# A change to a kernel

A Trainium2 kernel in raw Bass. Each change is traced through the code before it is run; then its result is given, and at the end why.

## The inputs

From the reference program:

~~~python
kernel_name = 'mk_gnn_preln_d4_gnn_r16_f4b2e1'
~~~

The reference program's inputs, by name, type and shape:

~~~text
x: float32 [6250, 128]
src: int32 [200000]
dst: int32 [200000]
edge_attr_16: float32 [200000, 16]
edge_type_8: int32 [200000]
L0_gnn_W_l: float32 [128, 128]
L0_gnn_b_l: float32 [128]
L0_gnn_W_r: float32 [128, 128]
L1_gnn_coeff: float32 [8, 2]
L1_gnn_W: float32 [3, 128, 128]
L1_gnn_h_bias: float32 [128]
L1_gnn_loop_weight: float32 [128, 128]
L2_gnn_Wq: float32 [128, 128]
L2_gnn_bq: float32 [128]
L2_gnn_Wk: float32 [128, 128]
L2_gnn_bk: float32 [128]
L2_gnn_Wv: float32 [128, 128]
L2_gnn_bv: float32 [128]
L2_gnn_We: float32 [16, 128]
L2_gnn_Wskip: float32 [128, 128]
L2_gnn_bskip: float32 [128]
L2_gnn_Wbeta: float32 [384, 1]
~~~

## The kernel

This version passes the check below. Parts that the changes do not touch are left out, as marked.

~~~python
import concourse.bass as bass
from concourse import mybir
from concourse.alu_op_type import AluOpType as ALU
from contextlib import ExitStack
F32 = mybir.dt.float32
I32 = mybir.dt.int32
U16 = mybir.dt.uint16
BF16 = mybir.dt.bfloat16
F16 = mybir.dt.float16
ACT = mybir.ActivationFunctionType
AX = mybir.AxisListType
ENGINE = mybir.EngineType
P = 128
N, D, E = 6250, 128, 200000
NB = -(-N // P)
# ... lines 16 to 18 left out
EP, EC = P, 1564
EH = EP // 2
# ... lines 21 to 29 stand in the diff
QW = D + QE + HEADS
CQ = EC // 4
K = 16
GC = 4
DEALS = EC // GC
GB = 4
RING = 4
# ... lines 37 to 39 left out
CHUNKS = SPANS * CT
NOWHERE = DEALS * P
LIFT = 1 << 14
LOW = 64
BINS = 64
ATTR = 17
LB = 7
# ... lines 47 to 52 stand in the diff
EVERY = P // LOADS
FIRST = 6
LISTED = (TILES // 4 - 2 - FIRST) // EVERY
# ... lines 56 to 59 left out
        self.eng, self.sem, self.n = eng, sem, 0
    def link(self, ins):
        ins.then_inc(self.sem, 1)
        self.n += 1
        self.eng.wait_ge(self.sem, self.n)
def wide(stat, rows=NB):
# ... lines 66 to 71 left out
        last = nc.vector.bn_stats(moments[:, b, :], src[:, b, :])
# ... lines 73 to 85 left out
        last = nc.vector.tensor_scalar(tmp[:, b, :], src[:, b, :], stat[:, 0, b:b + 1], stat[:, 1, b:b + 1], ALU.subtract, ALU.mult)
# ... lines 87 to 105 left out
def blocks_of(nc, engine, table, first, count, below=NB):
# ... lines 107 to 110 left out
def build(nc, x_in, src_in, dst_in, ea_in, et_in, wl_in, bl_in, wr_in, coeff_in, w1_in, hb_in, loop_in,
          wq_in, bq_in, wk_in, bk_in, wv_in, bv_in, we_in, wskip_in, bskip_in, wbeta_in, out):
    h_tab = nc.dram_tensor("h_tab", (NB * P, D), F32).ap()
    kv_tab = nc.dram_tensor("kv_tab", (NB * P, 2 * D), F32).ap()
    dealt_dst = nc.dram_tensor("dealt_dst", (TRASH * K + TILES * P, WD), BF16).ap()
    staged = nc.dram_tensor("staged", (NOWHERE + P, K * WS), I32).ap()
    by_src = nc.dram_tensor("by_src", (TILES * P, WS), I32).ap()
    by_dst = dealt_dst[TRASH * K:, :]
    listed_dst = nc.dram_tensor("listed_dst", (LISTED, P), I32).ap()
    with ExitStack() as keep:
# ... lines 121 to 126 stand in the diff
        def ranks_of(name, where):
            return (sb(f"chunk_{name}", [P, EC], F32, where), sb(f"slot_{name}", [P, EC], F32, where),
# ... lines 129 to 131 left out
        tmp = sb("tmp", [P, NB, D])
        stat = sb("stat", [P, 4, NB])
        moments = sb("moments", [P, NB, 6])
        ident = sb("ident", [P, P])
        place = sb("place", [P, P])
        minus = sb("minus", [P, P])
        before = sb("before", [P, P], F16)
        blk_dst = sb("blk_dst", [1, TILES], I32)
        blk_src = sb("blk_src", [1, TILES], I32)
# ... lines 141 to 145 left out
        eps = sb("eps", [P, 1])
        trash = sb("trash", [P, RING])
        with ExitStack() as edges:
            ranks_src = ranks_of("src", edges)
            words_src = sb("words_src", [P, EC, 2], F32, edges)
            chunk_row = sb("chunk_row", [P, CHUNKS], I32, edges)
            with ExitStack() as others:
# ... lines 153 to 158 left out
                done_with = rank_phase(nc, x_in, src_in, dst_in, et_in, x, h, tmp, moments, stat, ident, place, minus, before, lane, blk_dst, blk_src,
                                       ends_src, eps, trash, ranks_dst, ranks_src, words_dst, words_src, h_tab, by_dst, staged, first_done,
                                       shift, ends, rises, owner, chunk_no)
                done_with = deal_phase(nc, ranks_dst, shift, words_dst, place, trash, dealt_dst, sent_dst, done_with,
                                       ends, rises, owner, chunk_no, chunk_row)
            with ExitStack() as sums0:
                acc = sb("acc0", [P, NB, D + 1], F32, sums0)
# ... lines 166 to 172 stand in the diff
            of = Weights(nc, sums1)
            flat = tmp[:].rearrange("p b d -> p (b d)")
            scan = [flat[:, n * TILES:(n + 1) * TILES].unsqueeze(2) for n in range(3)]
            relation_phase(nc, acc, x, scan, place, minus, lane, ident, blk_dst, blk_src, by_dst, by_src, listed_dst, h_tab, done_with, coeff_in, of,
                           (w1_in, hb_in, loop_in, wq_in, bq_in, wk_in, bk_in, wv_in, bv_in, we_in, wskip_in, bskip_in, wbeta_in))
            with ExitStack() as heads:
                qtab = sb("qtab", [P, NB, QW], F32, heads)
                skip = tmp
                part = sb("guard_score", [P, 2, NB, HEADS], F32, heads)
                zs = sb("zs", [P, NB], F32, heads)
                project_phase(nc, acc, x, h, tmp, moments, stat, ident, eps, of, scan + [ends_src], code, kv_tab, qtab, skip, zs,
                              by_src, rep_row, rep, part, guard_rows)
                att = acc[:].rearrange("p b c -> p (b c)")[:, 0:NB * (D + HEADS)].rearrange(
# ... lines 186 to 192 stand in the diff
               shift, ends, rises, owner, chunk_no):
    with ExitStack() as own:
        sb = lambda name, shape, dt=F32: own.enter_context(nc.sbuf_tensor(name, list(shape), dt))
        done_with = []
        def sem(name):
            done_with.append(own.enter_context(nc.semaphore(name)))
            return done_with[-1]
# ... lines 200 to 204 left out
        onehot = [sb(f"onehot{s}", [P, EC], F16)[:] for s in range(2)]
        onehot += [after_zero[:, t * EC // 2:(t + 1) * EC // 2].bitcast(F16) for t in range(BINS_AHEAD - 2)]
        room = tmp[:].rearrange("p b d -> p (b d)")
# ... lines 208 to 226 left out
        tile_no = sb("tile_no", [BINS, TILES], F16)
# ... lines 228 to 242 left out
        oh_ready = [sem(f"onehot_ready{s}") for s in range(2)]
# ... lines 244 to 256 left out
        with nc.Block() as block:
# ... lines 258 to 459 left out
            def _(pe):
                pe.wait_ge(consts, 1)
                for turn in range(2):
# ... lines 463 to 508 left out
                        last = nc.tensor.matmul(banks[1][:, c, 0:CQ], last_lift[:], row_eq[:, cut], start=False, stop=True)
# ... lines 510 to 516 stand in the diff
class Fetcher:
    def __init__(self, nc, own, engine, tag, table, width, begin, lists=None, edges=None, room=None):
        self.nc, self.engine, self.table, self.begin, self.width = nc, engine, table, begin, width
        self.lists, self.edges = lists, edges
        if room is None:
            self.listed = [own.enter_context(nc.sbuf_tensor(f"{tag}_listed{n}", [1, P], I32))[:] for n in range(2)]
# ... lines 523 to 526 left out
        self.listed_ready, self.rows_ready = ([own.enter_context(nc.semaphore(f"{tag}_{name}_ready{n}")) for n in range(2)] for name in ("listed", "fetched"))
        self.semaphores = self.listed_ready + self.rows_ready
        self.count = (TILES // 4 - 2 - begin) // EVERY
# ... lines 530 to 534 left out
    def load_list(self, eng, n):
# ... lines 536 to 539 left out
        eng.dma_start(self.listed[n % 2], self.edges[t * P:(t + 1) * P, 0:1].rearrange("r w -> w r"),
                      allow_slow_non_contiguous=True).then_inc(self.listed_ready[n % 2], 16)
    def step(self, eng, q, freed):
        if q < self.begin or q - self.begin >= self.count * EVERY:
            return
        n, first = (q - self.begin) // EVERY, (q - self.begin) % EVERY * LOADS
        if q == self.begin:
            self.load_list(eng, 0)
        if first == 0:
# ... lines 549 to 551 left out
            if n + 1 < self.count:
                self.load_list(eng, n + 1)
        _, rows = self.nc.values_load_multi_w_load_instructions(
            self.listed[n % 2][0:1, first:first + LOADS], engines=(self.engine,), min_val=0, max_val=NB * P - 1,
            skip_runtime_bounds_check_because="the sort writes row numbers below NB * P")
        for r in range(LOADS):
# ... lines 558 to 564 stand in the diff
    with ExitStack() as own:
        sb = lambda name, shape, dt=F32: own.enter_context(nc.sbuf_tensor(f"{tag}_{name}", list(shape), dt))
        sem = lambda name: own.enter_context(nc.semaphore(f"{tag}_{name}"))
        words = [sb(f"words{b}", [P, T16, 3], I32) for b in range(3)]
# ... lines 569 to 584 stand in the diff
                blocks = tiles_of(sorted_edges, T16)
# ... lines 586 to 604 stand in the diff
                        pool.wait_ge(summed, pairs_of(q - RING))
                    k, at = q // Q16, q % Q16 * H
# ... lines 607 to 613 stand in the diff
            @block.vector
            def _(dve):
                def one_hots(q):
                    k, at = q // Q16, q % Q16 * H
                    if q >= RING:
# ... lines 619 to 632 stand in the diff
                    for j in range(H):
                        if j % 2 == 0:
                            dve.wait_ge(summed, pairs_of(q - 1) + j // 2 + 1)
                        if q * H + j > 0:
                            dve.wait_ge(added, q * H + j)
                        a = acc[:, bass.ds(blocks[j], 1), :]
                        nc.vector.tensor_tensor(a, a, sums[q % SUMS][:, j:j + 1, 0:P], ALU.add).then_inc(added, 1)
            @block.tensor
# ... lines 641 to 655 stand in the diff
                        done = nc.tensor.matmul(sums[q % SUMS][:, j, 0:P], of[j], onehot[b][:, j, :],
                                                start=True, stop=True)
                        if j % 2 == 1:
                            done.then_inc(summed, 1)
class Dealer:
    def __init__(self, nc, own, tag, ranks, carried, dt, span, place, table, sent, room=None):
        self.nc, self.carried, self.dt, self.span, self.place, self.table = nc, carried, dt, span, place, table
        self.chunk, self.slot, self.first, self.opened = ranks
        self.ints = 0 if dt == BF16 else 1
        sb = lambda name, shape, dt=F32: own.enter_context(nc.sbuf_tensor(f"{tag}_{name}", list(shape), dt))
        self.semaphores = []
        def sem(name):
            self.semaphores.append(own.enter_context(nc.semaphore(f"{tag}_{name}")))
            return self.semaphores[-1]
# ... lines 670 to 691 left out
        self.moves, table = ps("moves"), ps("table")
        self.places, self.iota = table, table[:, GB * GC * K:GB * GC * K + P]
        self.in_slot = table[:, 0:GB * GC * K].rearrange("p (c k) -> p c k", k=K)
        self.parted, self.framed, self.spread, self.laid = sem("parted"), sem("framed"), sem("spread"), sem("laid")
# ... lines 696 to 705 left out
        iota = self.iota[0:BINS, :].unsqueeze(1).to_broadcast([BINS, n, P])
        of = lambda table, at: table[:, at:at + n].unsqueeze(2).to_broadcast([BINS, n, P])
# ... lines 708 to 721 left out
        at = lo % GB * GC
        in_slot = self.in_slot[:, at:at + n, :]
        to = self.filled[b][:, 0:n, :].rearrange("p c (k w) -> p c k w", k=K)
        for first, last, of in words:
# ... lines 726 to 739 left out
        k, m, at = g // GB % 2, g // self.span % 2, g % self.span * GC
# ... lines 741 to 784 left out
        pair, count = g // 2 % (RING // 2), min(2, DEALS - g)
# ... lines 786 to 798 left out
        self.table = table.rearrange("(r k) w -> r (k w)", k=K)
# ... lines 800 to 804 left out
        self.onehot = [sb16(f"onehot_of{b}", [P, GB, P, GC]) for b in range(2)]
# ... lines 806 to 808 left out
        self.numbered = own.enter_context(nc.semaphore(f"{tag}_numbered"))
        self.semaphores.append(self.numbered)
        words = self.places[:, GB * GC * K:GB * GC * K + P * GC // 2]
        self.words_of_numbers, self.iota16 = words, words.bitcast(BF16).rearrange("p (j c) -> p j c", c=GC)
        self.iota = self.iota16[:, 0:K, 0]
# ... lines 814 to 818 left out
        for to, of, n in ((self.chunk16, self.chunk, EC), (self.first16, self.first, DEALS + 1), (self.opened16, self.opened, DEALS)):
# ... lines 820 to 833 left out
        iota = self.iota16[0:BINS, :, :]
        of = lambda table, at: table[:, at:at + GB].unsqueeze(1).to_broadcast([BINS, P, GB])
# ... lines 836 to 868 left out
        pool.indirect_dma_start(self.table, bass.IndirectOffsetOnAxis(ap=self.rows[:, r:r + 1], axis=0),
                                self.out[r].rearrange("p k w -> p (k w)"), None).then_inc(self.sent[r], 16)
# ... lines 871 to 874 left out
        self.nc, self.ends, self.rises, self.owner, self.chunk_no, self.chunk_row = nc, ends, rises, owner, chunk_no, chunk_row
        sb = lambda name, shape: own.enter_context(nc.sbuf_tensor(f"chunks_{name}", list(shape), F32))
        sem = lambda name: own.enter_context(nc.semaphore(f"chunks_{name}"))
# ... lines 878 to 885 left out
        own = self.owner[:, m * P:m * P + n]
# ... lines 887 to 953 left out
def sum_deal_phase(nc, acc, place, blk, sorted_edges, listed, table, ranks, words_src, ea_in, room, staged, sent, rows_ready, done_with,
                   x, bias, w_raw, wl_in, bl_in, wr_in):
    H, AHEAD, cols, WORDS = G // 2, 2, D + 1, 4
    QUADS = TILES // H
    BATCH = ATTR * GC
    with ExitStack() as own:
        sb = lambda name, shape, dt=F32: own.enter_context(nc.sbuf_tensor(f"l0_{name}", list(shape), dt))
        done_here = []
        def sem(name):
            done_here.append(own.enter_context(nc.semaphore(f"l0_{name}")))
            return done_here[-1]
# ... lines 965 to 967 left out
        words = [sb(f"words{b}", [P, T16, WD], BF16) for b in range(WORDS)]
        index = [sb(f"index{b}", [P, T16, 1], I32) for b in range(WORDS)]
        rows = [sb(f"rows{b}", [P, H, cols]) for b in range(RING)]
        onehot = [sb(f"onehot{b}", [P, H, P]) for b in range(RING)]
        sums = [own.enter_context(nc.psum_tensor(f"l0_sums{b}", [P, H, GAP], F32)) for b in range(2)]
        words_ready = [sem(f"words_ready{b}") for b in range(WORDS)]
        indexed, oh_ready, summed, added, cleared = sem("indexed"), sem("onehot_ready"), sem("pair_summed"), sem("added"), sem("cleared")
        w_loaded = sem("w_loaded")
        pairs_of = lambda q: 2 * (q + 1)
# ... lines 977 to 979 left out
        taken = lambda q: 0 if by_sp.number_at(q) is None else 1
        far_words, far_index = sb("far_words", [P, LISTED, 2], BF16), sb("far_index", [P, LISTED, 1], I32)
        far_loaded, far_indexed, far_stored = sem("far_loaded"), sem("far_indexed"), sem("far_stored")
        Q16 = T16 // H
        with nc.Block() as block:
            @block.sync
            def _(sp):
                blocks = tiles_of(sorted_edges, T16)
# ... lines 988 to 994 left out
                        sp.dma_start(attr[k % 2][part, 0:hi - lo, :], of[:, lo:hi, :]).then_inc(attr_ready[k % 2], 16)
# ... lines 996 to 1002 stand in the diff
                sp.dma_start(far_words[:], sorted_edges.rearrange("(t p) w -> p t w", p=P)[:, far:TILES:4 * EVERY, 0:2]).then_inc(far_loaded, 16)
                attributes(0)
                sp.wait_ge(far_indexed, 1)
                sp.dma_start(listed.rearrange("n p -> p n"), far_index[:].rearrange("p n a -> p (n a)"), allow_slow_non_contiguous=True).then_inc(far_stored, 16)
                for q in range(QUADS):
# ... lines 1008 to 1014 stand in the diff
                    if q % 2 == 1 and q - 1 < DEALS:
                        deal.store(sp, q - 1)
                    if q == 12:
                        sp.dma_start(w_raw[:, 0, :], wl_in).then_inc(w_loaded, 16)
                        sp.dma_start(w_raw[:, 1, :], wr_in).then_inc(w_loaded, 16)
# ... lines 1020 to 1023 left out
            def _(pool):
                for sem in done_with:
                    pool.sem_clear(sem)
                for q in range(QUADS):
                    b = q % RING
                    if q >= RING:
                        pool.wait_ge(summed, pairs_of(q - RING))
                    if q % Q16 == 0:
                        pool.wait_ge(indexed, q // Q16 + 1)
# ... lines 1033 to 1095 left out
            def _(pe):
                pe.wait_ge(cleared, 1)
                gathered = [0] * RING
                for q in range(QUADS):
# ... lines 1100 to 1102 left out
                    pe.wait_ge(oh_ready, q + 1)
                    gathered[b] += H - taken(q)
                    pe.wait_ge(rows_ready[b], 16 * gathered[b])
# ... lines 1106 to 1109 left out
                    for j in range(H):
                        if j % 2 == 0 and q >= 2:
                            pe.wait_ge(added, (q - 2) * H + j + 2)
                        done = nc.tensor.matmul(sums[q % 2][:, j, 0:cols], onehot[b][:, j, :], of[j],
                                                start=True, stop=True)
# ... lines 1115 to 1121 stand in the diff
        def sem(name):
            done_here.append(own.enter_context(nc.semaphore(f"l0n_{name}")))
            return done_here[-1]
        ps = lambda name: own.enter_context(nc.psum_tensor(f"l0n_{name}", [P, LB + 1, P], F32))
# ... lines 1126 to 1130 left out
        taken, turned, copied, product, summed = sem("taken"), sem("turned"), sem("copied"), sem("product"), sem("summed")
        var_ready, root_ready, centred, h_ready, h_stored = sem("var"), sem("root"), sem("centred"), sem("h_ready"), sem("h_stored")
        R = NB // LB
# ... lines 1134 to 1140 stand in the diff
            def _(sp):
                rows = h_tab.rearrange("(r b p) d -> r p b d", b=LB, p=P)
                lists = by_src.rearrange("(t s k) w -> s t (k w)", s=CT, k=K)
                for k in range(CHUNKS):
                    sp.wait_ge(fetch_ready[k % FETCH], 16 * (k // FETCH + 1))
                    m, n = k // CT, span_tiles(k // CT)
                    sp.dma_start(lists[k % CT, m * P:m * P + n], fetched[k % FETCH][0:n]).then_inc(fetch_stored[k % FETCH], 16)
# ... lines 1148 to 1155 left out
                for n in range(FETCH):
                    sp.wait_ge(fetch_stored[n], 16 * (-(-(CHUNKS - n) // FETCH)))
# ... lines 1158 to 1235 left out
class Weights:
    QS, ZS = D + QE + 1 + D, D + QE
    LOADS = 16
    def __init__(self, nc, own):
        self.nc = nc
        sb = lambda name, shape: own.enter_context(nc.sbuf_tensor(f"w_{name}", list(shape), F32))
        sem = lambda name: own.enter_context(nc.semaphore(f"w_{name}"))
# ... lines 1243 to 1250 left out
        sb = lambda name, shape: own.enter_context(self.nc.sbuf_tensor(f"w_{name}", list(shape), F32))
# ... lines 1252 to 1307 left out
def relation_phase(nc, acc, x, scan, place, minus, lane, ident, blk_dst, blk_src, by_dst, by_src, listed_dst, h_tab, done_with, coeff_in, of, weights_in):
    H, AHEAD, WORDS = G // 2, 2, 4
    QUADS, T4 = TILES // H, RING * H
    with ExitStack() as own:
        sb = lambda name, shape, dt=F32: own.enter_context(nc.sbuf_tensor(f"l1_{name}", list(shape), dt))
        sem = lambda name: own.enter_context(nc.semaphore(f"l1_{name}"))
        words = [sb(f"words{b}", [P, T16, WD], BF16) for b in range(WORDS)]
        places = [sb(f"places{b}", [P, T16, 2], I32) for b in range(WORDS)]
# ... lines 1316 to 1320 left out
        onehot = [sb(f"onehot{b}", [P, H, P], BF16) for b in range(RING)]
        weighted = [sb(f"weighted{b}", [P, H, BASES, P]) for b in range(RING)]
        onehot_s = [sb(f"onehot_s{b}", [P, H, P], BF16) for b in range(RING)]
        tile_no = sb("tile_no", [P, TILES, 1])
        power = sb("power", [P, T4, 2], I32)
        mark, found = sb("mark", [P, T4, 1]), sb("found", [P, T4, 1])
        cont, codes = scan[0], scan[1]
        numbers = scan[2].rearrange("p t a -> p (t a)")
        ones = sb("ones", [1, P])
        blk_f = codes.rearrange("p t a -> p (t a)")[0:1, :]
        sums = [own.enter_context(nc.psum_tensor(f"l1_sums{s}", [P, H, GAP], F32)) for s in range(2)]
        pick = own.enter_context(nc.psum_tensor("l1_pick", [P, T4, 32], F32))
        table = own.enter_context(nc.psum_tensor("l1_table", [P, 512], F32))
        iota, iota_s = table[:, 0:P], table[:, P:2 * P]
        coeff_of = table[:, 2 * P:2 * P + RELS * BASES].rearrange("p (r b) -> p b r", b=BASES)
        laid = sem("laid")
        ps_w = own.enter_context(nc.psum_tensor("l1_weights", [P, 512], F32))
        of.scratch(own)
        dready = [sem(f"words_ready{b}") for b in range(WORDS)]
        sready = [sem(f"places_ready{b}") for b in range(WORDS)]
        indexed, weighing, weighed, coeff_loaded = sem("indexed"), sem("weighing"), sem("weighed"), sem("coeff_loaded")
        rows_ready = [sem(f"rows_ready{b}") for b in range(RING)]
        scaled, summed, added, cleared = sem("scaled"), sem("pair_summed"), sem("added"), sem("cleared")
        oh_ready, ohs_ready, picked = sem("onehot_ready"), sem("onehot_s_ready"), sem("picked")
        decoded, links, kept, steps, numbered = sem("decoded"), sem("links"), sem("kept"), sem("steps"), sem("numbered")
        blk_ready, spread_out, read_out = sem("blk_ready"), sem("blocks_spread"), sem("read_out")
        spread = [sums[c // 2][:].rearrange("p (b j) w -> p b (j w)", b=2)[:, c % 2, 0:TILES // 4] for c in range(4)]
        pairs_of = lambda q: 2 * (q + 1)
        freed = lambda q: (summed, pairs_of(q))
        by_sp = Fetcher(nc, own, ENGINE.SP, "l1_sp", h_tab, D, FIRST, lists=listed_dst)
        taken = lambda q: 0 if by_sp.number_at(q) is None else 1
        Q16 = T16 // H
        with nc.Block() as block:
            @block.sync
            def _(sp):
# ... lines 1356 to 1374 stand in the diff
                nc.gpsimd.iota(tile_no[:].rearrange("p t a -> p (t a)"), pattern=[[CODE, TILES]], base=0, channel_multiplier=0,
                               allow_small_or_imprecise_dtypes=True).then_inc(numbered, 1)
                for q in range(QUADS):
                    b = q % RING
                    if q >= RING:
                        pool.wait_ge(summed, pairs_of(q - RING))
                    if q % Q16 == 0:
                        pool.wait_ge(indexed, q // Q16 + 1)
                    pool.nop(nofuse=True)
                    for j in range(H - taken(q)):
                        pool.indirect_dma_start(rows[b][:, j, :], None, h_tab,
                                                bass.IndirectOffsetOnAxis(ap=index[q // Q16 % WORDS][:, q % Q16 * H + j, :], axis=0)).then_inc(rows_ready[b], 16)
                for sem in done_with:
                    pool.sem_clear(sem)
            @block.scalar
            def _(act):
                for q in range(QUADS):
                    b = q % RING
                    if q >= RING:
                        act.wait_ge(summed, pairs_of(q - RING))
# ... lines 1395 to 1403 left out
            def _(dve):
# ... lines 1405 to 1422 left out
                def one_hots(q):
# ... lines 1424 to 1426 left out
                    one_hot(nc, onehot[s][:], iota, words[b][:, at:at + H, 2:3], H).then_inc(oh_ready, 1)
                    if q >= RING:
                        dve.wait_ge(picked, q - RING + 1)
                    if at == 0:
                        dve.wait_ge(sready[b], 16 * (q // Q16 // WORDS + 1))
                    one_hot(nc, onehot_s[s][:], iota_s, places[b][:].bitcast(F32)[:, at:at + H, 1:2], H).then_inc(ohs_ready, 1)
                def add_up(q):
                    blocks = blocks_of(nc, ENGINE.DVE, blk_dst, q * H, H)
                    for j in range(H):
                        if j % 2 == 0:
                            dve.wait_ge(summed, pairs_of(q - 1) + j // 2 + 1)
                        if q * H + j > 0:
                            dve.wait_ge(added, q * H + j)
                        a = acc[:, bass.ds(blocks[j], 1), :]
                        nc.vector.tensor_tensor(a, a, sums[q % 2][:, j:j + 1, :], ALU.add).then_inc(added, 1)
                    if q % 48 == 47 and q // 48 < NB // LB:
# ... lines 1443 to 1454 stand in the diff
                dve.wait_ge(coeff_loaded, 16)
                nc.vector.tensor_copy(table[:, 2 * P:2 * P + RELS * BASES], coeff[:].rearrange("p r b -> p (r b)"))
                nc.vector.tensor_copy(iota, place[:])
                nc.vector.tensor_copy(iota_s, minus[:]).then_inc(laid, 1)
                dve.wait_ge(laid, 1)
# ... lines 1460 to 1471 left out
                dve.wait_ge(numbered, 1)
                for q in range(QUADS):
                    if q % Q16 == 0 and q + 2 * Q16 < QUADS:
                        prepare(q // Q16 + 2)
# ... lines 1476 to 1482 stand in the diff
                    if q == 36:
                        of.vector_multiply(dve, ps_w)
            @block.tensor
            def _(pe):
# ... lines 1487 to 1492 left out
                gathered = [0] * RING
# ... lines 1494 to 1520 left out
    cont, codes, largest, ends_src = scan
# ... lines 1522 to 1525 left out
    for first in range(0, NB, G):
# ... lines 1527 to 1546 left out
        sb = lambda name, shape, dt=F32: own.enter_context(nc.sbuf_tensor(f"l2p_{name}", list(shape), dt))
        sem = lambda name: own.enter_context(nc.semaphore(f"l2p_{name}"))
# ... lines 1549 to 1554 left out
        turned, copied, product, summed = sem("turned"), sem("copied"), sem("product"), sem("summed")
# ... lines 1556 to 1684 left out
def attend_phase(nc, whole, acc, qtab, h, part, guard_rows, x, skip, ident, place, blk, by_src, kv_tab, moments, stat):
    T2, Q = 2 * G, G // 2
    SCALE = HC ** -0.5
    C = D + HEADS
    with ExitStack() as own:
        sb = lambda name, shape, dt=F32: own.enter_context(nc.sbuf_tensor(f"l2_{name}", list(shape), dt))
        sem = lambda name: own.enter_context(nc.semaphore(f"l2_{name}"))
        ps = lambda name, shape: own.enter_context(nc.psum_tensor(f"l2_{name}", shape, F32))
        AHEAD, SIZE = 8, Q * WS
        own_words = sb("words", [P, 4, SIZE], I32)
        lent = (moments[:].rearrange("p b c -> p (b c)").bitcast(I32), stat[:].rearrange("p n b -> p (n b)").bitcast(I32))
        flat_words = [own_words[:, n, :] for n in range(4)] + [lent[0][:, n * SIZE:(n + 1) * SIZE] for n in range(3)] + [lent[1][:, 0:SIZE]]
        words = [w.rearrange("p (t w) -> p t w", w=WS) for w in flat_words]
        kv = [sb(f"kv{s}", [P, G, 2 * D]) for s in range(2)]
        room, used = h[:].rearrange("p b d -> p (b d)"), [0]
        def carve(tiles, size):
            at = used[0]
            used[0] += tiles * size
            return room[:, at:at + tiles * size].rearrange("p (t c) -> p t c", t=tiles)
        onehot = [carve(G, P) for s in range(2)]
# ... lines 1705 to 1709 left out
        ps_t = [ps(f"ps_t{q}", [P, Q, P]) for q in range(2)]
        ps_q = [ps(f"ps_q{q}", [P, Q, GAP]) for q in range(2)]
        ps_s = ps("ps_s", [P, Q, GAP])
        one = sb("one", [P, 1])
        guard_steps, guard_ready = sem("guard_steps"), sem("guard_ready")
        words_ready = [sem(f"words_ready{b}") for b in range(AHEAD)]
# ... lines 1716 to 1722 stand in the diff
        laid_by = sem("laid_by")
        freed = lambda m: (laid_by, 16 * (by_sp.number_at(m) + 1))
        gathers_upto = lambda m: sum(Q - taken(n) for n in range(m % 4, m + 1, 4))
# ... lines 1726 to 1982 left out
def kernel(**inputs):
# ... lines 1984 to 1989 left out
    for name in _INS:
        a = _np.ascontiguousarray(inputs[name])
        arrays[f"in_{name}"] = a
        args.append(nc.dram_tensor(f"in_{name}", a.shape, _mybir.dt.from_np(a.dtype), kind="ExternalInput").ap())
# ... lines 1994 to 1997 left out
~~~

## The check

Each version is built for the chip and then run in the instruction-level simulator with its race detector on. The run must end, and the outputs must be finite and agree with the reference within bounds. A version can fail by a data race, a semaphore race, a deadlock, NaN or inf, wrong values, a read of memory that it has not written, or a refusal by the build. The simulator fills memory that was never written with NaN and refuses most reads of bytes that still belong to an earlier tile. The race detector takes semaphore waits and drains, with what follows from them, as order. Queue order serves between TensorE's matmuls and transposes, except in the row-tile case below; on another engine it does not order a compute instruction's write after an earlier compute instruction's read, whatever the distance. It also counts as data races, when nothing orders them, two engines on one PSUM bank and 32-partition quadrant, reads included; two matmuls from different row tiles of one tiling mode into one bank and quadrant; and two Pool instructions in which different Q7 cores both read or both write the same 16 partitions, the cores being counted from each operand's start partition. A wait on an engine's compute instruction covers its earlier compute instructions. Most reads of SBUF or PSUM bytes last written under another tensor's name are refused, padding included.

## Change 1, to the kernel above

~~~diff
--- before.py
+++ after.py
@@ -21,9 +21,8 @@
 C0, C1 = 1563, 1562
 NBIN = NB + 1
 G = 8
-TILES = -(-(E // P + NB) // (2 * G)) * 2 * G
-GROUPS = TILES // G
-ITERS = GROUPS // 2
+QUAD = 4
+TILES = -(-(E // P + NB) // QUAD) * QUAD
 WD, CS = 4, 2 + ED
 WS = CS + 1
 QE = HEADS * ED
@@ -47,6 +46,7 @@
 GAP = 256
 CODE = 512
 T16 = 16
+SIXTEENS = -(-TILES // T16)
 LN_EPS = 1e-5
 BINS_AHEAD = 4
 LOADS = 8
@@ -121,6 +121,7 @@
         first_done = keep.enter_context(nc.semaphore("first_done"))
         sent_dst, sent_src = ([keep.enter_context(nc.semaphore(f"sent_{name}{r}")) for r in range(RING)] for name in ("dst", "src"))
         guard_rows = keep.enter_context(nc.semaphore("guard_rows"))
+        fetch_ready = [keep.enter_context(nc.semaphore(f"l0n_fetch_ready{n}")) for n in range(6)]
         rows_ready = [keep.enter_context(nc.semaphore(f"l0_rows_ready{b}")) for b in range(RING)]
         def sb(name, shape, dt=F32, where=keep):
             return where.enter_context(nc.sbuf_tensor(name, list(shape), dt))
@@ -166,7 +167,7 @@
                 w_raw, bias0 = sb("w_raw", [P, 2, D], F32, sums0), sb("bias0", [P, D], F32, sums0)
                 done_with = sum_deal_phase(nc, acc, place, blk_dst, by_dst, listed_dst, h_tab, ranks_src, words_src, ea_in, tmp, staged, sent_src, rows_ready, done_with,
                                x, bias0, w_raw, wl_in, bl_in, wr_in)
-                done_with = mean_phase(nc, acc, x, h, tmp, moments, stat, ident, eps, w_raw, h_tab, words_src, chunk_row, staged, by_src, done_with)
+                done_with = mean_phase(nc, acc, x, h, tmp, moments, stat, ident, eps, w_raw, h_tab, words_src, chunk_row, staged, by_src, fetch_ready, done_with)
         with ExitStack() as sums1:
             acc = sb("acc1", [P, NB, 2 * D], F32, sums1)
             acc3 = acc[:].rearrange("p b c -> p (b c)")[:, 0:NB * D].rearrange("p (b c) -> p b c", c=D)
@@ -186,7 +187,7 @@
                     "p (b c) -> p b c", c=D + HEADS)
                 attend_phase(nc, acc, att, qtab, h, part, guard_rows, x, skip, ident, place, blk_src, by_src, kv_tab, moments, stat)
                 beta_phase(nc, att, skip, zs, x, h, qtab[:, :, 0:D], moments, stat, eps, of.wz[:], h_tab)
-            sum_phase(nc, "l3", acc3, minus, blk_src, by_src, h_tab)
+            sum_phase(nc, "l3", acc3, minus, blk_src, by_src, h_tab, h, ident, tmp, acc[:].rearrange("p b c -> p (b c)")[:, NB * D:])
             final_phase(nc, acc3, x, ident, out)
 def rank_phase(nc, x_in, src_in, dst_in, et_in, x, h, tmp, moments, stat, ident, place, minus, before, lane,
                blk_dst, blk_src, ends_src, eps, trash, ranks_dst, ranks_src, words_dst, words_src, h_tab, by_dst, staged, first_done,
@@ -510,7 +511,10 @@
                     last.then_inc(row_found, 1)
     return done_with
 def tiles_of(table, count):
-    return table.rearrange("(g j p) w -> g p j w", j=count, p=P)
+    tiles = table.rearrange("(t p) w -> p t w", p=P)
+    return [tiles[:, first:min(first + count, TILES), :] for first in range(0, TILES, count)]
+def tiles_in(k):
+    return min(T16, TILES - k * T16)
 def one_hot(nc, dve_out, place, places, tiles):
     return nc.vector.tensor_tensor(dve_out, place.unsqueeze(1).to_broadcast([P, tiles, P]),
                                    places.to_broadcast([P, tiles, P]), ALU.is_equal)
@@ -558,7 +562,7 @@
             eng.dma_start(self.rows[n % 2][first + r:first + r + 1, 0:self.table.shape[1]], self.table[bass.ds(rows[r], 1), :]).then_inc(self.rows_ready[n % 2], 16)
     def wait_rows(self, eng, n):
         eng.wait_ge(self.rows_ready[n % 2], 16 * P * (n // 2 + 1))
-def sum_phase(nc, tag, acc, place, blk, sorted_edges, table):
+def sum_phase(nc, tag, acc, place, blk, sorted_edges, table, h, ident, room_a, room_b):
     H, AHEAD, SUMS = G // 2, 2, 3
     Q16 = T16 // H
     QUADS = TILES // H
@@ -569,16 +573,38 @@
         rows = [sb(f"rows{b}", [P, H, D]) for b in range(RING)]
         onehot = [sb(f"onehot{b}", [P, H, P]) for b in range(RING)]
         sums = [own.enter_context(nc.psum_tensor(f"{tag}_sums{b}", [P, H, GAP], F32)) for b in range(SUMS)]
-        iota = own.enter_context(nc.psum_tensor(f"{tag}_iota", [P, P], F32))
+        iota = own.enter_context(nc.psum_tensor(f"{tag}_iota", [P, P], F32))[:]
+        picked = own.enter_context(nc.psum_tensor(f"{tag}_picked", [P, 512], F32))
+        key = picked[:, 3 * D:4 * D]
         laid = sem("laid")
         words_ready = [sem(f"words_ready{b}") for b in range(3)]
         rows_ready = [sem(f"rows_ready{b}") for b in range(RING)]
         oh_ready, summed, added, cleared = sem("onehot_ready"), sem("pair_summed"), sem("added"), sem("cleared")
         pairs_of = lambda q: 2 * (q + 1)
         freed = lambda q: (summed, pairs_of(q))
+        TURN, WINDOW, CHUNK = 19, 8, 7
+        COUNT = (QUADS - 1 - TURN - WINDOW - 2) // WINDOW + 1
+        used_at = lambda n: TURN + WINDOW * n + WINDOW + 2
+        picked_at = lambda q: (q - TURN - WINDOW - 2) // WINDOW if q >= used_at(0) and (q - used_at(0)) % WINDOW == 0 else None
+        turn_of = lambda q: divmod(q - TURN, WINDOW)
+        LOW = 32
+        half_a = room_a[:].rearrange("p b d -> p (b d)").bitcast(BF16)
+        half_b = room_b.bitcast(BF16)
+        terms = [half_a[:, b * 3 * D:(b + 1) * 3 * D] for b in range(LOW)] + [half_b[:, b * 3 * D:(b + 1) * 3 * D] for b in range(NB - LOW)]
+        terms_a = half_a[:, 0:LOW * 3 * D].rearrange("p (b k d) -> p b k d", k=3, d=D)
+        terms_b = half_b[:, 0:(NB - LOW) * 3 * D].rearrange("p (b k d) -> p b k d", k=3, d=D)
+        marks = [half_b[:, (NB - LOW) * 3 * D + r * CHUNK * P:(NB - LOW) * 3 * D + (r + 1) * CHUNK * P].rearrange("p (b e) -> p b e", e=P) for r in range(3)]
+        far_key, far_keyf = sb("far_key", [P, COUNT, 1], I32), sb("far_keyf", [P, COUNT, 1])
+        diagonal, ones, key16 = sb("diagonal", [P, P]), sb("key_ones", [P, P]), sb("key16", [P, P], U16)
+        node, put = sb("node", [P, NB]), [sb(f"put{n}", [P, D]) for n in range(2)]
+        far_loaded, far_ready, numbered = sem("far_loaded"), sem("far_ready"), sem("numbered")
+        split, rest_ready = sem("split"), sem("rest_ready")
+        diag_ready, key_made, keyed = sem("diag_ready"), sem("key_made"), sem("keyed")
+        marked, chunk_used, put_steps, put_ready = sem("marked"), sem("chunk_used"), sem("put_steps"), sem("put_ready")
         by_sp = Fetcher(nc, own, ENGINE.SP, f"{tag}_sp", table, D, 0, edges=sorted_edges)
         by_act = Fetcher(nc, own, ENGINE.Activation, f"{tag}_act", table, D, EVERY // 2, edges=sorted_edges)
         fetched_at = lambda q: [(f, f.number_at(q)) for f in (by_sp, by_act) if f.number_at(q) is not None]
+        taken = lambda q: len(fetched_at(q)) + (picked_at(q) is not None)
         with nc.Block() as block:
             @block.sync
             def _(sp):
@@ -586,19 +612,27 @@
                 def load_words(k):
                     if k >= 3:
                         sp.wait_ge(summed, pairs_of((k - 2) * Q16 - 1))
-                    sp.dma_start(words[k % 3][:], blocks[k][:, :, 0:3]).then_inc(words_ready[k % 3], 16)
+                    sp.dma_start(words[k % 3][:, 0:tiles_in(k), :], blocks[k][:, :, 0:3]).then_inc(words_ready[k % 3], 16)
                 for k in range(2):
                     load_words(k)
+                first = 4 * used_at(0) + 3
+                sp.dma_start(far_key[:], sorted_edges.rearrange("(t p) w -> p t w", p=P)[:, first:TILES:4 * WINDOW, 0:1][:, 0:COUNT, :], allow_slow_non_contiguous=True).then_inc(far_loaded, 16)
                 for q in range(QUADS):
-                    if q % Q16 == 0 and q // Q16 + 2 < TILES // T16:
+                    if q % Q16 == 0 and q // Q16 + 2 < SIXTEENS:
                         load_words(q // Q16 + 2)
                     by_sp.step(sp, q, freed)
             @block.scalar
             def _(act):
+                for k in range(3):
+                    if k:
+                        act.wait_ge(rest_ready, 2 * k)
+                    nc.scalar.activation(terms_a[:, :, k, :], h[:, 0:LOW, :], ACT.Copy).then_inc(split, 1)
+                    nc.scalar.activation(terms_b[:, :, k, :], h[:, LOW:NB, :], ACT.Copy).then_inc(split, 1)
                 for q in range(QUADS):
                     by_act.step(act, q, freed)
             @block.gpsimd
             def _(pool):
+                nc.gpsimd.iota(node[:], pattern=[[P, NB]], base=0, channel_multiplier=1, allow_small_or_imprecise_dtypes=True).then_inc(numbered, 1)
                 for q in range(QUADS):
                     b = q % RING
                     if q >= RING:
@@ -607,7 +641,7 @@
                     if at == 0:
                         pool.wait_ge(words_ready[k % 3], 16 * (k // 3 + 1))
                     pool.nop(nofuse=True)
-                    for j in range(H - len(fetched_at(q))):
+                    for j in range(H - taken(q)):
                         pool.indirect_dma_start(rows[b][:, j, :], None, table,
                                                 bass.IndirectOffsetOnAxis(ap=words[k % 3][:, at + j, 0:1], axis=0)
                                                 ).then_inc(rows_ready[b], 16)
@@ -619,14 +653,67 @@
                         dve.wait_ge(summed, pairs_of(q - RING))
                     if at == 0:
                         dve.wait_ge(words_ready[k % 3], 16 * (k // 3 + 1))
-                    one_hot(nc, onehot[q % RING][:], iota[:], words[k % 3][:].bitcast(F32)[:, at:at + H, 2:3], H).then_inc(oh_ready, 1)
+                    one_hot(nc, onehot[q % RING][:], iota, words[k % 3][:].bitcast(F32)[:, at:at + H, 2:3], H).then_inc(oh_ready, 1)
                 nc.vector.memset(acc[:], 0.0).then_inc(cleared, 1)
-                nc.vector.tensor_copy(iota[:], place[:]).then_inc(laid, 1)
+                nc.vector.memset(ones[:], 1.0)
+                nc.vector.tensor_copy(iota, place[:]).then_inc(laid, 1)
                 dve.wait_ge(laid, 1)
                 for q in range(AHEAD):
                     one_hots(q)
                 dve.wait_ge(cleared, 1)
+                def split_off(k):
+                    dve.wait_ge(split, 2 * k + 2)
+                    nc.vector.tensor_tensor(h[:, 0:LOW, :], h[:, 0:LOW, :], terms_a[:, :, k, :], ALU.subtract).then_inc(rest_ready, 1)
+                    nc.vector.tensor_tensor(h[:, LOW:NB, :], h[:, LOW:NB, :], terms_b[:, :, k, :], ALU.subtract).then_inc(rest_ready, 1)
+                def lay_key(n):
+                    dve.wait_ge(far_ready, 1)
+                    dve.wait_ge(key_made, n)
+                    nc.vector.tensor_scalar(diagonal[:], ident[:], far_keyf[:, n, :], None, ALU.mult).then_inc(diag_ready, 1)
+                def take_key(n):
+                    dve.wait_ge(key_made, n + 1)
+                    dve.wait_ge(marked, CHUNK * n)
+                    nc.vector.tensor_copy(key16[:], key).then_inc(keyed, 1)
+                def mark(n, c):
+                    at = CHUNK * n + c
+                    if c == 0:
+                        dve.wait_ge(keyed, n + 1)
+                    if at == 0:
+                        dve.wait_ge(numbered, 1)
+                    if at >= 3:
+                        dve.wait_ge(chunk_used, at - 2)
+                    for j in range(CHUNK):
+                        b = c * CHUNK + j
+                        last = nc.vector.tensor_scalar(marks[at % 3][:, j, :], key16[:], node[:, b:b + 1], None, ALU.is_equal)
+                    last.then_inc(marked, 1)
+                def put_together(n):
+                    dve.wait_ge(chunk_used, CHUNK * (n + 1))
+                    dve.wait_ge(key_made, min(n + 2, COUNT))
+                    if n >= 2:
+                        dve.wait_ge(summed, pairs_of(used_at(n - 2)))
+                    to = put[n % 2][:]
+                    nc.vector.tensor_copy(to, picked[:, 2 * D:3 * D]).then_inc(put_steps, 1)
+                    dve.wait_ge(put_steps, 2 * n + 1)
+                    nc.vector.tensor_tensor(to, to, picked[:, D:2 * D], ALU.add).then_inc(put_steps, 1)
+                    dve.wait_ge(put_steps, 2 * n + 2)
+                    nc.vector.tensor_tensor(to, to, picked[:, 0:D], ALU.add).then_inc(put_ready, 1)
+                def pick_step(q):
+                    n, c = turn_of(q + 3)
+                    if c == 0 and 0 <= n < COUNT:
+                        lay_key(n)
+                    n, c = turn_of(q)
+                    if c == 0 and 0 <= n - 1 < COUNT:
+                        put_together(n - 1)
+                    if c == 0 and 0 <= n < COUNT:
+                        take_key(n)
+                    if c < CHUNK and 0 <= n < COUNT:
+                        mark(n, c)
                 for q in range(QUADS):
+                    if q in (3, 6):
+                        split_off(q // 3 - 1)
+                    if q == 9:
+                        dve.wait_ge(far_loaded, 16)
+                        nc.vector.tensor_copy(far_keyf[:], far_key[:]).then_inc(far_ready, 1)
+                    pick_step(q)
                     if q + AHEAD < QUADS:
                         one_hots(q + AHEAD)
                     blocks = blocks_of(nc, ENGINE.DVE, blk, q * H, H)
@@ -641,15 +728,41 @@
             def _(pe):
                 pe.wait_ge(cleared, 1)
                 gathered = [0] * RING
+                def spread_key(n):
+                    pe.wait_ge(diag_ready, n + 1)
+                    nc.tensor.matmul(key, ones[:], diagonal[:], start=True, stop=True).then_inc(key_made, 1)
+                def pick(n, c):
+                    at = CHUNK * n + c
+                    if at == 0:
+                        pe.wait_ge(split, 6)
+                    if c == 0:
+                        pe.wait_ge(keyed, n + 1)
+                    if c == 0 and n:
+                        pe.wait_ge(put_ready, n)
+                    pe.wait_ge(marked, at + 1)
+                    for j in range(CHUNK):
+                        b = c * CHUNK + j
+                        last = nc.tensor.matmul(picked[:, 0:3 * D], marks[at % 3][:, j, :], terms[b], start=(b == 0), stop=(b == NB - 1))
+                    last.then_inc(chunk_used, 1)
+                def pick_step(q):
+                    n, c = turn_of(q - 1)
+                    if c < CHUNK and 0 <= n < COUNT:
+                        pick(n, c)
+                    if c == CHUNK - 1 and 0 <= n + 1 < COUNT:
+                        spread_key(n + 1)
                 for q in range(QUADS):
                     b = q % RING
+                    pick_step(q)
                     pe.wait_ge(oh_ready, q + 1)
-                    gathered[b] += H - len(fetched_at(q))
+                    gathered[b] += H - taken(q)
                     pe.wait_ge(rows_ready[b], 16 * gathered[b])
                     of = [rows[b][:, j, :] for j in range(H)]
                     for fetcher, n in fetched_at(q):
                         fetcher.wait_rows(pe, n)
                         of[H - 1] = fetcher.rows[n % 2]
+                    if picked_at(q) is not None:
+                        pe.wait_ge(put_ready, picked_at(q) + 1)
+                        of[H - 1] = put[picked_at(q) % 2][:]
                     for j in range(H):
                         if j % 2 == 0 and q >= SUMS:
                             pe.wait_ge(added, (q - SUMS) * H + j + 2)
@@ -996,7 +1109,7 @@
                 def load(k):
                     if k >= WORDS:
                         sp.wait_ge(summed, pairs_of((k - WORDS + 1) * Q16 - 1))
-                    sp.dma_start(words[k % WORDS][:], blocks[k]).then_inc(words_ready[k % WORDS], 16)
+                    sp.dma_start(words[k % WORDS][:, 0:tiles_in(k), :], blocks[k]).then_inc(words_ready[k % WORDS], 16)
                 for k in range(WORDS):
                     load(k)
                 far = 4 * by_sp.quad_of(0) + 3
@@ -1008,7 +1121,7 @@
                     if q == FIRST:
                         sp.wait_ge(far_stored, 16)
                     by_sp.step(sp, q, freed)
-                    if q % Q16 == 2 and WORDS <= q // Q16 + WORDS - 1 < TILES // T16:
+                    if q % Q16 == 2 and WORDS <= q // Q16 + WORDS - 1 < SIXTEENS:
                         load(q // Q16 + WORDS - 1)
                     if q % ATTR == 8 and q // ATTR + 1 < DEALS // ATTR:
                         attributes(q // ATTR + 1)
@@ -1115,7 +1228,7 @@
                         if j % 2 == 1:
                             done.then_inc(summed, 1)
     return deal.semaphores + done_here
-def mean_phase(nc, acc, x, h, tmp, moments, stat, ident, eps, w_raw, h_tab, room, chunk_row, staged, by_src, done_with):
+def mean_phase(nc, acc, x, h, tmp, moments, stat, ident, eps, w_raw, h_tab, room, chunk_row, staged, by_src, fetch_ready, done_with):
     with ExitStack() as own:
         sb = lambda name, shape, dt=F32: own.enter_context(nc.sbuf_tensor(f"l0n_{name}", list(shape), dt))
         done_here = []
@@ -1134,7 +1247,7 @@
         FETCH = 6
         flat = room[:].rearrange("p c w -> p (c w)").bitcast(I32)
         fetched = [flat[:, n * K * WS:(n + 1) * K * WS] for n in range(FETCH)]
-        fetch_ready, fetch_stored = ([sem(f"{name}{n}") for n in range(FETCH)] for name in ("fetch_ready", "fetch_stored"))
+        fetch_stored = [sem(f"fetch_stored{n}") for n in range(FETCH)]
         SHARE = -(-CHUNKS // R)
         with nc.Block() as block:
             @block.sync
@@ -1356,19 +1469,19 @@
                 sp.dma_start(coeff[:].rearrange("p r b -> p (r b)"),
                              coeff_in.rearrange("r b -> (r b)").unsqueeze(0).to_broadcast([P, RELS * BASES])).then_inc(coeff_loaded, 16)
                 blocks_d, blocks_s = tiles_of(by_dst, T16), tiles_of(by_src, T16)
-                for k in range(TILES // T16):
+                for k in range(SIXTEENS):
                     if k == WORDS:
                         of.sync(sp, *weights_in)
                     b, served = k % WORDS, (k - WORDS + 1) * Q16
                     if k >= WORDS:
                         sp.wait_ge(oh_ready, served)
-                    sp.dma_start(words[b][:], blocks_d[k]).then_inc(dready[b], 16)
+                    sp.dma_start(words[b][:, 0:tiles_in(k), :], blocks_d[k]).then_inc(dready[b], 16)
                     if k >= WORDS:
                         sp.wait_ge(ohs_ready, served)
-                    sp.dma_start(places[b][:], blocks_s[k][:, :, 1:3]).then_inc(sready[b], 16)
+                    sp.dma_start(places[b][:, 0:tiles_in(k), :], blocks_s[k][:, :, 1:3]).then_inc(sready[b], 16)
                     for q in range((k - WORDS + 1) * Q16, (k - WORDS + 2) * Q16):
                         by_sp.step(sp, q, freed)
-                for q in range((TILES // T16 - WORDS + 1) * Q16, QUADS):
+                for q in range((SIXTEENS - WORDS + 1) * Q16, QUADS):
                     by_sp.step(sp, q, freed)
             @block.gpsimd
             def _(pool):
@@ -1443,12 +1556,13 @@
                         here = part_of(q // 48)
                         nc.vector.tensor_tensor(x[:, here, :], x[:, here, :], of.bias1[:].unsqueeze(1).to_broadcast([P, LB, D]), ALU.add)
                 def keep_edges(r):
-                    dve.wait_ge(picked, (r + 1) * RING)
+                    n = min(T4, TILES - r * T4)
+                    dve.wait_ge(picked, min((r + 1) * RING, QUADS))
                     nc.vector.tensor_scalar(power[:], pick[:, :, 0:2].bitcast(I32), 23, None, ALU.logical_shift_right).then_inc(decoded, 1)
                     dve.wait_ge(decoded, r + 1)
                     own_links.link(nc.vector.scalar_tensor_tensor(mark[:], power[:, :, 1:2], 2.0, power[:, :, 0:1], ALU.mult, ALU.max))
-                    own_links.link(nc.vector.scalar_tensor_tensor(found[:], mark[:], 0.0, tile_no[:, r * T4:(r + 1) * T4, :], ALU.is_gt, ALU.mult))
-                    nc.vector.tensor_tensor(codes[:, r * T4:(r + 1) * T4, :], found[:], mark[:], ALU.add).then_inc(kept, 1)
+                    own_links.link(nc.vector.scalar_tensor_tensor(found[:, 0:n, :], mark[:, 0:n, :], 0.0, tile_no[:, r * T4:r * T4 + n, :], ALU.is_gt, ALU.mult))
+                    nc.vector.tensor_tensor(codes[:, r * T4:r * T4 + n, :], found[:, 0:n, :], mark[:, 0:n, :], ALU.add).then_inc(kept, 1)
                 nc.vector.memset(ones[:], 1.0)
                 nc.vector.tensor_copy(blk_f, blk_src[:]).then_inc(blk_ready, 1)
                 nc.vector.memset(acc[:], 0.0).then_inc(cleared, 1)
@@ -1476,7 +1590,7 @@
                     if q + AHEAD < QUADS:
                         one_hots(q + AHEAD)
                     add_up(q)
-                    if q % RING == RING - 1:
+                    if q % RING == RING - 1 or q == QUADS - 1:
                         keep_edges(q // RING)
                     if q == 32:
                         of.vector_turn(dve, ch, ps_w)
@@ -1716,7 +1830,7 @@
         kv_ready = [sem(f"kv_ready{b}") for b in range(4)]
         names = ("onehot_ready", "flipped", "flip_copied", "queried", "multiplied", "scored", "exped", "msg_ready", "summed", "added", "steps", "apart_ready")
         oh_ready, flipped, flip_copied, queried, multiplied, scored, exped, msg_ready, summed, added, steps, apart_ready = (sem(n) for n in names)
-        HALVES = 2 * GROUPS
+        HALVES = TILES // Q
         by_sp = Fetcher(nc, own, ENGINE.SP, "l2_sp", kv_tab, 2 * D, 4, edges=by_src,
                         room=whole[:].rearrange("p b c -> p (b c)")[:, NB * C:])
         taken = lambda m: 0 if by_sp.number_at(m) is None else 1
~~~

### Trace

1. Hunks in order.
- Constants: TILES rounds to 4; GROUPS and ITERS go; SIXTEENS is added.
- `fetch_ready` moves from mean_phase to `keep`.
- sum_phase takes `h`, `ident`, `tmp` and the upper half of `acc1`.
- `tiles_of` returns slices; `tiles_in` is new.
- sum_phase gains PSUM `picked`/`key`, SBUF `far_key`, `far_keyf`, `diagonal`, `ones`, `key16`, `node`, `put`, 12 semaphores, and work on all five engines.
- sum_deal_phase and relation_phase use short last loads; `keep_edges` gets a short last round.
- HALVES becomes TILES // Q.

2. Sizes. NB = 49 and E // P + NB = 1611, so TILES = 1612, QUADS = 403 and SIXTEENS = 101; the last sixteen holds 12 tiles. Are 1612 tiles enough? The worst case is floor((200000 + 49·127)/128) = 1611. Enough. With EVERY = 16, LISTED = 395 // 16 = 24, as before. Fetcher counts are 25 (begin 0), 24 (begin 8) and 24 (begin 4), all unchanged.

3. Short loads. At k = 100 relation_phase fills `words[0][:, 0:12]`; tiles 12 to 15 keep the bytes of k = 96, under the same name. The last quad, 402, reads at = 8 to 11, all fresh. In sum_phase slot 1 has the same shape. Is k = 100 loaded? `q // Q16 + 2 < SIXTEENS` holds at q = 392. In sum_deal_phase `q // Q16 + 3 < 101` holds at q = 390. The relation DVE condition `q + 2 * Q16 < QUADS` holds at 392 (400 < 403), so prepare(100) is made. The tail of by_sp starts at 98·4 = 392, right after the last in-loop range 388..391.

4. `keep_edges`. The last call is at q = 402, r = 100: n = 12, wait picked ≥ min(404, 403) = 403, and it writes `codes[:, 1600:1612]`. `power` decodes all 16 slots of `pick`; the last four hold the previous round's PE results, and `mark` covers them but only 12 are used. The count can be met. The PE side is left out.

5. `fetch_ready`. The visible waits begin at 16, and `fetch_ready`, held in `keep`, is not shared with another phase. It leaves the clear list, and nothing printed uses it afterwards. The numbering of the 12 new sum_phase semaphores is not printed.

6. Room. `tmp` gives 6272·2 = 12544 bf16; 32 blocks of 384 take 12288. `room_b` also gives 12544; 17·384 = 6528 plus 3·7·128 = 2688 is 9216. `acc3` is columns 0 to 6271 of `acc1`, so its memset and adds miss `room_b`. Nothing printed after sum_phase reads `h` or `tmp`: final_phase takes acc3, x, ident and out. New SBUF tensors take about 3 KiB, where `qtab`, over 25 KiB, has been released.

7. Split of `h`. ACT k = 0 raises `split` to 2. DVE at q = 3 waits 2, subtracts, and `rest_ready` is 2. ACT k = 1 waits 2, and `split` is 4. DVE at q = 6 waits 4, which also covers its own earlier write through ACT's wait. ACT k = 2 waits 4, `split` is 6, and PE waits for 6 before the first pick. Can ACT's stall block PE? by_act begins at 8, and DVE at q = 6 needs only quads through 5. No cycle. Three bf16 terms carry the fp32 significand.

8. Key list. used_at(0) = 29 and COUNT = 373 // 8 + 1 = 47; the last use is quad 397. The slice starts at 119 with step 32, last tile 1591, next 1623: 47 elements. `far_loaded` reaches 16 and is awaited at q = 9, before lay_key(0) at q = 16. Could a pick share a quad with a Fetcher? Picks lie at 5 modulo 8. Fetch quads are at 16-steps from begins 0 and 8; `number_at` is left out, but 25 windows reach 400, leaving an offset of at most 2. No collision. Pool and PE both subtract the same `taken(q)`.

9. First turn. DVE q = 16 makes `diagonal` and `diag_ready` 1. PE q = 18 has divmod(-2, 8) = (-1, 6), so spread_key(0) runs. `ones` was written earlier on DVE than the awaited `diag_ready`, so it is covered. DVE q = 19 waits key_made 1, copies `key` into `key16`, and marks chunk 0 after `keyed` and `numbered`. PE q = 20 waits marked 1 and picks. key16 as uint16 holds row numbers up to 6271 exactly. `node[p, b]` = 128b + p matches the (b p) row order.

10. Middle turn n = 20. lay_key is at DVE q = 176 and waits key_made 20, which PE gave at q = 170. put_together(19) at DVE 179 waits chunk_used 140 and key_made 21, both issued by PE at q = 178, whose sums DVE has already taken. take_key(20) waits marked 140, closing the rewrite of `key16`. mark at index 140 waits chunk_used 138, three slots back. PE 180 waits keyed 21, put_ready 20 and marked 141. Every producer stands in an earlier iteration. Does the wait run backwards anywhere? PE q = 180 needs DVE's 179 pick_step, which itself needs PE only through 178.

11. Bank of `picked`. `key` shares the 2 KiB tensor with columns 0:384. The Trainium skill's page "PSUM — Partial Sum Buffer" says that `first_mm` clears the bits of the whole bank. spread_key(n+1) comes after pick(n, 6), whose b = 48 closes the group, and before pick(n+1, 0), which starts afresh. Data of `picked` stays. DVE reads `picked` only after `key_made` for the next key, and PE writes again only after `keyed` and `put_ready`. The last one, n = 46, waits min(48, 47) = 47 at q = 395, ahead of use at 397.

12. Does `iota` share that bank? `sums` take six banks, `iota` and `picked` one each if tensors are bank-rounded: eight exactly. Packed at bytes 12288 and 12800, picked[:, 0:384] would end at 14336, inside iota's bank, and DVE's one_hots would meet PE's picks. The printed code does not give the allocator's rounding. The shapes fit the rounded reading, since `key` is carved from `picked` rather than given a ninth bank. Open.

13. `put`. n ≥ 2 waits `summed` of used_at(n-2), so the PE read of that slot is over. Each in-place add follows `put_steps` 2n+1 or 2n+2, with one PSUM input. DVE reads PSUM, ACT and Pool touch only SBUF here, so operands are legal. Pad rows of `h` meet zero marks; beta_phase's writes are left out, though h_tab is stored over whole blocks.

14. HALVES = 403 is odd; the attend loops are left out, with words kept per half and kv_ready over four slots.

15. Weighing. No printed line gives a failure. The riskiest access is DVE's read of `picked` against PE's writes, closed by `dve.wait_ge(key_made, min(n + 2, COUNT))` together with PE's `put_ready` and `keyed` waits. Remaining doubts are bank placement and unseen users of the odd quad count. The forecast is a pass.

Verdict before the run: it passes the check (chance of passing: 71 in 100).

### Result

The version passed the check. It also gave the right result on a Trainium2 chip.

## Why change 1 passed

A near version failed with a data race:

~~~text
PsumBankConflict: PSUM bank conflict (core 0): PE WRITE(l3_table) and the earlier DVE READ(l3_table) both use PSUM bank 6, partitions 0-31, and nothing orders them: the earlier instruction is DVE instruction #12826 and engine PE is only synchronized with DVE instructions through #12825.
Prior Instruction I-260870 : DVE TensorTensor wait:S[l3_pair_summed]>=30 out=[dt.float32@l3_onehot2_set:[[512, 128], [1, 512]]] in=[dt.float32@l3_table_set:[[512, 128], [0, 4], [1, 128]], dt.float32@l3_words1_set+26:[[48, 128], [3, 4], [0, 128]]] op=AluOpType.is_equal  update:S[l3_onehot_ready]++1
[cut]
~~~

From that version to this one (the hunks that bear on the fault; 2 others are left out):

~~~diff
--- before.py
+++ after.py
@@ -574,7 +574,7 @@
         onehot = [sb(f"onehot{b}", [P, H, P]) for b in range(RING)]
         sums = [own.enter_context(nc.psum_tensor(f"{tag}_sums{b}", [P, H, GAP], F32)) for b in range(SUMS)]
-        table_ps = own.enter_context(nc.psum_tensor(f"{tag}_table", [P, 512], F32))
-        iota, key = table_ps[:, 0:P], table_ps[:, P:2 * P]
+        iota = own.enter_context(nc.psum_tensor(f"{tag}_iota", [P, P], F32))[:]
         picked = own.enter_context(nc.psum_tensor(f"{tag}_picked", [P, 512], F32))
+        key = picked[:, 3 * D:4 * D]
         laid = sem("laid")
         words_ready = [sem(f"words_ready{b}") for b in range(3)]
@@ -688,4 +688,5 @@
                 def put_together(n):
                     dve.wait_ge(chunk_used, CHUNK * (n + 1))
+                    dve.wait_ge(key_made, min(n + 2, COUNT))
                     if n >= 2:
                         dve.wait_ge(summed, pairs_of(used_at(n - 2)))
@@ -737,4 +736,6 @@
                     if at == 0:
                         pe.wait_ge(split, 6)
+                    if c == 0:
+                        pe.wait_ge(keyed, n + 1)
                     if c == 0 and n:
                         pe.wait_ge(put_ready, n)
@@ -745,10 +746,9 @@
                     last.then_inc(chunk_used, 1)
                 def pick_step(q):
-                    n, c = turn_of(q + 2)
-                    if c == 0 and 0 <= n < COUNT:
-                        spread_key(n)
                     n, c = turn_of(q - 1)
                     if c < CHUNK and 0 <= n < COUNT:
                         pick(n, c)
+                    if c == CHUNK - 1 and 0 <= n + 1 < COUNT:
+                        spread_key(n + 1)
                 for q in range(QUADS):
                     b = q % RING
~~~

The place most easily broken was the bank holding the spread key. In the near version `iota` and `key` were both slices of `table_ps`. DVE reads `iota` in every `one_hots`, and `spread_key` writes `key` from PE.

The message fits that pair. Its wait `l3_pair_summed>=30` gives 2·(q−4+1) = 30, so it is `one_hots(18)`, issued in DVE's trip 16 after `lay_key(0)`. PE's `spread_key(0)` came at trip 17 and had waited only for `diag_ready`, likely #12825. The one-hot read, #12826, follows it, and nothing held PE back.

Now `iota` is its own tensor, touched by DVE alone, and `key = picked[:, 3 * D:4 * D]` shares a bank with PE's sums. There each alternation is closed:
- `pe.wait_ge(keyed, n + 1)` puts `take_key(n)` before `pick(n, 0)`.
- `pe.wait_ge(put_ready, n)` puts the reads of term n−1 before it too.
- `spread_key(n + 1)` is issued after `pick(n, 6)`.
- `dve.wait_ge(key_made, min(n + 2, COUNT))` holds `put_together(n)` until that matmul has landed.

The deciding rule is in the message and on the Trainium skill's PSUM page: two engines on one bank and quadrant must be ordered, even at disjoint columns. The near version on a chip: not run.

The trace in hindsight. The forecast was right. Step 11 decided it: it follows `key` and the picked terms through one bank and names the waits both ways. Step 12 described the near version's very fault, `iota` meeting PE writes in one bank, and left the placement open. The pass settles that for the check, since sharing would have left the same conflict unordered; the six banks of `sums` also agree with the message's bank 6.

Steps 8, 12 and 14 leaned on left-out or unknown matter: `number_at`, the allocator's rounding, and the attend loops with 403 halves. The pass shows none of these failed here. Steps 4, 5 and 13 likewise marked unseen lines.

To carry over. When a change adds a TensorE result to PSUM, list every access of other engines to that whole bank, constants such as `iota` included, and check a wait in both directions for each, not only for the columns written.
